# A change to a kernel

A Trainium2 kernel in raw Bass. Each change is traced through the code before it is run; then its result is given, and at the end why.

## The inputs

From the reference program:

~~~python
kernel_name = 'mk_xattn_ffn_d1_seqx_r8_d9a661'
~~~

The reference program's inputs, by name, type and shape:

~~~text
x: float32 [2, 512, 128]
ctx_1024: float32 [2, 32, 128]
L0_xattn_Wq: float32 [128, 128]
L0_xattn_Wk: float32 [128, 128]
L0_xattn_Wv: float32 [128, 128]
L0_xattn_Wo: float32 [128, 128]
L0_xattn_bo: float32 [128]
L0_ffn_centroids: float32 [8, 128]
L0_ffn_gamma: float32 [8, 128]
L0_ffn_beta: float32 [8, 128]
L0_ffn_W1: float32 [8, 512, 128]
L0_ffn_b1: float32 [8, 512]
L0_ffn_W2: float32 [8, 128, 512]
L0_ffn_b2: float32 [8, 128]
~~~

## The kernel

This version passes the check below. Parts that the changes do not touch are left out, as marked.

~~~python
from contextlib import ExitStack
import concourse.bass as bass
from concourse import mybir
F32 = mybir.dt.float32
BF16 = mybir.dt.bfloat16
I32 = mybir.dt.int32
ALU = mybir.AluOpType
ACT = mybir.ActivationFunctionType
X = mybir.AxisListType.X
P = 128
B, T, D = 2, 512, 128
TB = T // P
NT = B * TB
KV = 32
H, HD = 16, 8
HC = P // KV
C = H // HC
E, F = 8, 512
FC = F // P
EPS = 1e-5
SCALE = float(HD) ** -0.5
NEG = -1e37
NS = NT + E - 1
ROW = D + 4
# ... lines 25 to 40 stand in the diff
    ctx = ExitStack()
    with ctx:
        def sb(name, shape, dt=F32):
            return ctx.enter_context(nc.sbuf_tensor(name, shape, dt))
        def sem(name):
            return ctx.enter_context(nc.semaphore(name))
        xs = sb("xs", [P, NT, D])
        xts = sb("xts", [P, NT * P])
        pas = sb("pas", [P, PA_W])
        pbs = sb("pbs", [P, PB_W])
# ... lines 51 to 62 stand in the diff
        wo_ext = pbs[:, PB["wot"]:PB["wot"] + YW]
        desc = cfs[:, CF["desc"]:CF["desc"] + E]
        kblk = sb("kblk", [P, B, H, KV])
        ctx4 = sb("ctx4", [P, B, HC, KV])
        v4 = sb("v4", [P, B, C, VW])
        ms = sb("ms", [P, B, H * KV])
# ... lines 69 to 76 stand in the diff
        nm2 = sb("nm2", [P, B, TB, 2, H], BF16)
        nmt = sb("nmt", [2 * H, B, T], BF16)
        pt = sb("pt", [P, B, C, T])
        rden = sb("rden", [P, B, TB * C, HC])
        o = sb("o", [P, B, T])
        ot = sb("ot", [P, B, T])
# ... lines 83 to 96 stand in the diff
        onesf = sb("onesf", [P, E])
        end = sb("end", [P, 2, E])
        posn = sb("posn", [P, 2, NT, E])
        slot = sb("slot", [P, NT], I32)
        ge = sb("ge", [P, 5, NS + 1, E])
        es = sb("es", [P, 2, NS + 1])
        etab = sb("etab", [P, NS + 1], I32)
        gsel = sb("gsel", [P, NS + 1])
# ... lines 105 to 110 stand in the diff
        fb = sb("fb", [P, 2, D])
        alane = sb("alane", [P, LANES])
# ... lines 113 to 145 stand in the diff
            eng.wait_ge(s_t2, n + 1)
# ... lines 147 to 161 stand in the diff
                    load_tile(sp, i * 4 + j, j)
            for n in range(12, NS):
                load_tile(sp, n, n % LANES)
# ... lines 165 to 178 stand in the diff
                c0 = PA["ctx"] + b * KV
# ... lines 180 to 245 stand in the diff
                if n >= 3:
                    send(n - 3, (n - 3) % LANES)
            for j in range(LANES):
                pool.wait_ge(s_out[j], 16 * ((NS - 1 - j) // LANES + 1))
# ... lines 250 to 295 stand in the diff
        def _(dve):
            chain = [0]
            def link(ins):
                chain[0] += 1
                ins.then_inc(s_dve, 1)
                dve.wait_ge(s_dve, chain[0])
            def stats(b):
                dve.wait_ge(s_x[b], 16)
                for t in range(b * TB, (b + 1) * TB):
                    last = nc.vector.bn_stats(st[:, t, :], xs[:, t, :])
                link(last)
                for t in range(b * TB, (b + 1) * TB):
                    last = nc.vector.bn_aggr(mv[:, t, :], st[:, t, :])
                link(last)
# ... lines 310 to 330 stand in the diff
                    v4[:, b, :, 0:HC * HD], ps[:, 5, b * P:(b + 1) * P].rearrange("p (c n) -> p c n", c=C),
                    cfs[:, CF["vmask"]:CF["vmask"] + HC * HD].unsqueeze(1).to_broadcast([P, C, HC * HD]),
                    ALU.mult).then_inc(s_v4, 1)
            normalise(1)
# ... lines 335 to 342 stand in the diff
                nc.vector.tensor_tensor(nm2[:, b, :, 1, :], nm[:, b, :, :], nm2[:, b, :, 0, :],
# ... lines 344 to 350 stand in the diff
            head_max(1, 0)
            head_max(1, 1)
            shift_rows(0)
            head_max(1, 2)
            head_max(1, 3)
            split(1)
            shift_rows(1)
            for b in range(B):
                dve.wait_ge(s_pv, b + 1)
                pv = ps[:, 4:6, :].rearrange("p a (u n) -> p (a u) n", n=64)
                link(nc.vector.reciprocal(rden[:, b, :, :], pv[:, :, HC * HD:VW]))
                nc.vector.tensor_tensor(
                    o[:, b, :].rearrange("p (u h d) -> p u h d", h=HC, d=HD),
                    pv[:, :, 0:HC * HD].rearrange("p u (h d) -> p u h d", h=HC),
                    rden[:, b, :, :].unsqueeze(3).to_broadcast([P, TB * C, HC, HD]), ALU.mult).then_inc(s_o, 1)
                t = slice(b * TB, (b + 1) * TB)
                yb = 6 if b == 0 else 2
# ... lines 368 to 390 stand in the diff
            link(nc.vector.tensor_tensor_scan(end[:, 0, :], onesf[:, :], cnt[:, 1, :], 0.0, ALU.mult, ALU.add))
            link(nc.vector.tensor_tensor(end[:, 1, :], end[:, 0, :], cnt[:, 1, :], ALU.subtract))
            link(nc.vector.tensor_tensor(posn[:, 0, :, :], rank[:, 0:NT, :],
                                         end[:, 1, :].unsqueeze(1).to_broadcast([P, NT, E]), ALU.add))
# ... lines 395 to 405 stand in the diff
                                         end[:, 0, :].unsqueeze(1).to_broadcast([P, S1, E]), ALU.is_ge))
            link(nc.vector.tensor_reduce(es[:, 0, :], ge[:, 0, :, :], X, ALU.add))
            link(nc.vector.tensor_scalar(es[:, 1, :], es[:, 0, :], float(E - 1), None, ALU.min))
            nc.vector.tensor_copy(etab[:, :], es[:, 1, :]).then_inc(s_etab, 1)
            link(nc.vector.tensor_tensor(ge[:, 1, :, :], es[:, 1, :].unsqueeze(2).to_broadcast([P, S1, E]),
# ... lines 411 to 417 left out
            dve.wait_ge(s_bcast, 1)
            nc.vector.engine_nop().then_inc(s_t2, LANES)
            nc.vector.engine_nop().then_inc(s_fin, LANES)
            nc.vector.engine_nop().then_inc(s_sentout, LANES)
            nc.vector.engine_nop().then_inc(s_zts, CREDIT)
            nc.vector.engine_nop().then_inc(s_hs, CREDIT)
            def scale_shift(n, par):
# ... lines 425 to 437 stand in the diff
                                        b2b[:, bass.ds(e, 1), :].rearrange("p a n -> p (a n)"),
                                        ALU.add).then_inc(s_fb, 1)
                dve.wait_ge(s_fb, n + 1)
                nc.vector.scalar_tensor_tensor(fin[:, lane, :], fb[:, par, :], alane[:, lane:lane + 1],
                                               t2[:, lane, :], ALU.mult, ALU.add).then_inc(s_fin, 1)
            scale_shift(0, 0)
# ... lines 444 to 450 stand in the diff
                ee = [dve.snap(r, min_val=0, max_val=E - 1) for r in regs]
                for j in range(4):
                    s = i * 4 + 2 + j
                    scale_shift(s + 1, (j + 1) % 2)
                    add_bias(s, j % 2, ee[j + 2])
                    finish(i * 4 + j, j % 2, j, ee[j])
            ee = [dve.value_load(etab[0:1, n:n + 1], min_val=0, max_val=E - 1) for n in range(12, NS)]
            add_bias(NS - 1, (NS - 1) % 2, ee[2])
            for n in range(12, NS):
                finish(n, n % 2, n % LANES, ee[n - 12])
        @block.tensor
        def _(pe):
            mm = nc.tensor.matmul
# ... lines 464 to 509 stand in the diff
                n = b * C + c
                if n >= 2:
                    pe.wait_ge(s_exp, n - 1)
                pe.wait_ge(s_nmts, b + 1)
                bank = ps[:, 2 + c % 2, :]
                mm(bank, ms[:, b, c * P:(c + 1) * P], xnt[:, b * T:(b + 1) * T], start=True, stop=False)
                mm(bank[:, 0:KV], causal, identb[0:KV, 0:KV], start=False, stop=False)
                mm(bank, cbs[0:2 * H, CB["spread"] + c * P:CB["spread"] + (c + 1) * P], nmt[:, b, :],
                   start=False, stop=True).then_inc(s_st, 1)
            def weigh(b, c):
                pe.wait_ge(s_exp, b * C + c + 1)
                for k in range(TB):
                    u = k * C + c
                    last = mm(ps[:, 4 + u // 8, (u % 8) * 64:(u % 8) * 64 + VW], pt[:, b, c, k * P:(k + 1) * P],
# ... lines 524 to 545 stand in the diff
            scores(1, 2)
            scores(1, 3)
# ... lines 548 to 569 stand in the diff
            last.then_inc(s_rank, 1)
            def turn(n, par, lane, seen):
# ... lines 572 to 587 stand in the diff
                for c in range(FC):
                    last = mm(ps[:, 4 + par, 0:D], hts[:, par, c * P:(c + 1) * P],
                              w2s[:, bass.ds(e, 1), c * D:(c + 1) * D].rearrange("p a n -> p (a n)"),
# ... lines 591 to 623 stand in the diff
    r = np.arange(P)
    cf[:, CF["ident"]:CF["ident"] + P] = np.eye(P)
    cf[:, CF["center"]:CF["center"] + P] = np.eye(P) - 1.0 / D
    cf[:, CF["hmask"]:CF["hmask"] + H] = r[:, None] // HD == np.arange(H)[None]
# ... lines 628 to 633 left out
    cb = np.zeros((P, CB_W), np.float32)
# ... lines 635 to 637 left out
    rows = np.arange(2 * H)[:, None] % H
# ... lines 639 to 641 left out
def kernel(x, ctx_1024, L0_xattn_Wq, L0_xattn_Wk, L0_xattn_Wv, L0_xattn_Wo, L0_xattn_bo, L0_ffn_centroids,
# ... lines 643 to 647 left out
    def a(v):
        return np.asarray(v)
    cf, cb = constants()
    arrays = {
        "x": np.ascontiguousarray(a(x)),
        "xt": np.ascontiguousarray(a(x).reshape(B * T, D).T),
        "pa": np.ascontiguousarray(np.concatenate([
# ... lines 655 to 664 stand in the diff
    nc = bacc.Bacc("TRN2", target_bir_lowering=False, num_devices=1)
    aps = [nc.dram_tensor(f"in_{k}", v.shape, mb.dt.from_np(v.dtype), kind="ExternalInput").ap()
           for k, v in arrays.items()]
    out = nc.dram_tensor("out", (B, T, D), mb.dt.float32, kind="ExternalOutput").ap()
# ... lines 669 to 671 left out
~~~

## The check

Each version is built for the chip and then run in the instruction-level simulator with its race detector on. The run must end, and the outputs must be finite and agree with the reference within bounds. A version can fail by a data race, a semaphore race, a deadlock, NaN or inf, wrong values, a read of memory that it has not written, or a refusal by the build. The simulator fills memory that was never written with NaN and refuses most reads of bytes that still belong to an earlier tile.

## Change 1, to the kernel above

~~~diff
--- before.py
+++ after.py
@@ -25,16 +25,17 @@
 LANES = 4
 VW = HC * HD + HC
 YW = D + E
+STOK = (0, 1, 5)
 NOBODY = 4096.0
 PA = dict(wk=0, ctx=128, wv=192, wq=320)
 PA_W = 448
-PB = dict(wo=0, wot=128, cen=256, gam=264, bet=272, bo=280)
-PB_W = 281
+PB = dict(wo=0, wot=128, cen=256, gam=264, bet=272, b1=280, bo=312)
+PB_W = 313
 CF = dict(ident=0, gap=128, center=136, hmask=264, vmask=280, ones=312, desc=316, token=324, expert=332, slot=340)
 CF_W = 356
 CB = dict(ident=0, before=128, ones=256, spread=384, causal=896)
 CB_W = 1024
-def xattn_moe(nc, x, xt, pa, pb, cf, cb, b12, w1, w2, out):
+def xattn_moe(nc, x, xt, pa, pb, cf, cb, b2, w1, w2, out):
     rows = nc.dram_tensor("dispatched", [NS * P, ROW], F32, kind="Internal").ap()
     out_rows = out.rearrange("b t d -> (b t) d")
     x_tiles = x.rearrange("b (t p) d -> b p t d", p=P)
@@ -51,12 +52,11 @@
         cfs = sb("cfs", [P, CF_W])
         cbw = sb("cbw", [P, CB_W], mybir.dt.uint16)
         cbs = cbw[:, :].bitcast(BF16)
-        b12s = sb("b12s", [1, E * F + E * D])
+        b2s = sb("b2s", [1, E * D])
         w1s = sb("w1s", [P, E, F])
         w2s = sb("w2s", [P, E, FC * D])
-        b12b = sb("b12b", [P, E * F + E * D])
-        b1b = b12b[:, 0:E * F].rearrange("p (e f) -> p e f", e=E)
-        b2b = b12b[:, E * F:].rearrange("p (e d) -> p e d", e=E)
+        b2b = sb("b2b", [P, E, D])
+        b1t = pbs[:, PB["b1"]:PB["b1"] + E * FC].rearrange("p (e c) -> p e c", e=E)
         ident = cfs[:, 0:P]
         identb = cbs[:, 0:P]
         identc = cfs[:, 0:YW]
@@ -69,8 +69,9 @@
         st = sb("st", [P, NT, 6])
         mv = sb("mv", [P, NT, 2])
         ve = sb("ve", [P, NT])
-        mhalf = sb("mhalf", [P, 2, NT])
+        sd = sb("sd", [P, NT])
         rs = sb("rs", [P, NT])
+        tiny = sb("tiny", [P, 4])
         xn = sb("xn", [P, NT, D])
         xnt = sb("xnt", [P, NT * P])
         nm = sb("nm", [P, B, TB, H])
@@ -83,14 +84,13 @@
         st2 = sb("st2", [P, NT, 6])
         mv2 = sb("mv2", [P, NT, 2])
         u2 = sb("u2", [P, B, 2, TB])
+        sd2 = sb("sd2", [P, B, 2, TB])
         r2 = sb("r2", [P, B, 2, TB])
-        nmr = sb("nmr", [P, B, 3, TB])
+        nmr = sb("nmr", [P, B, TB])
         mx = sb("mx", [P, NT])
         top = sb("top", [P, 3, B, TB, E])
         mx2 = sb("mx2", [P, NT])
         oh = sb("oh", [P, NT + 1, E], BF16)
-        sm = sb("sm", [P, NT])
-        al = sb("al", [P, 2, NT])
         pay = sb("pay", [P, NT, ROW])
         fill = sb("fill", [P, ROW])
         cnt = sb("cnt", [P, 2, E], I32)
@@ -105,6 +105,7 @@
         bsel = sb("bsel", [P, NS + 1])
         zl = sb("zl", [P, LANES, ROW])
         zts = sb("zts", [P, 2, P])
+        w1c = sb("w1c", [P, 2, F])
         hs = sb("hs", [P, 2, F])
         hts = sb("hts", [P, 2, F])
         t2 = sb("t2", [P, LANES, D])
@@ -113,33 +114,25 @@
         idx = sb("idx", [P, NS], I32)
         fin = sb("fin", [P, LANES, D])
         ps = ctx.enter_context(nc.psum_tensor("ps", [P, 8, 512], F32))
+        def sems(names):
+            return [sem(n) for n in names.split()]
         s_x = [sem(f"s_x{b}") for b in range(B)]
-        s_pa, s_pb, s_cf, s_cb, s_xt, s_b12, s_w1, s_w2 = [
-            sem(n) for n in ("s_pa", "s_pb", "s_cf", "s_cb", "s_xt", "s_b12", "s_w1", "s_w2")]
-        s_fill, s_prefill = sem("s_fill"), sem("s_prefill")
-        s_const, s_bcast, s_ctx4 = sem("s_const"), sem("s_bcast"), sem("s_ctx4")
-        s_kt, s_kblk, s_v4p, s_v4, s_vones = sem("s_kt"), sem("s_kblk"), sem("s_v4p"), sem("s_v4"), sem("s_vones")
-        s_cent, s_cents, s_woc, s_wocs = sem("s_cent"), sem("s_cents"), sem("s_woc"), sem("s_wocs")
-        s_m, s_ms = sem("s_m"), sem("s_ms")
-        s_ve, s_rs, s_xn, s_xnt, s_xnts = sem("s_ve"), sem("s_rs"), sem("s_xn"), sem("s_xnt"), sem("s_xnts")
-        s_xb = sem("s_xb")
-        s_stok, s_max, s_split, s_nmt, s_nmts = (
-            sem("s_stok"), sem("s_max"), sem("s_split"), sem("s_nmt"), sem("s_nmts"))
-        s_st, s_exp, s_pv, s_o, s_ot, s_ots, s_y = (
-            sem("s_st"), sem("s_exp"), sem("s_pv"), sem("s_o"), sem("s_ot"), sem("s_ots"), sem("s_y"))
-        s_mv2, s_mx, s_oh, s_sm, s_ex, s_al, s_nmr, s_paya, s_z = (
-            sem("s_mv2"), sem("s_mx"), sem("s_oh"), sem("s_sm"), sem("s_ex"), sem("s_al"), sem("s_nmr"),
-            sem("s_paya"), sem("s_z"))
-        s_rank, s_slot, s_etab, s_gsel, s_sent = (
-            sem("s_rank"), sem("s_slot"), sem("s_etab"), sem("s_gsel"), sem("s_sent"))
-        s_dve, s_pool = sem("s_dve"), sem("s_pool")
+        s_pa, s_pb, s_cf, s_cb, s_xt, s_b2, s_w1, s_w2, s_prefill = sems(
+            "s_pa s_pb s_cf s_cb s_xt s_b2 s_w1 s_w2 s_prefill")
+        s_fill, s_const, s_bcast, s_ctx4, s_kt, s_kblk, s_v4p, s_v4, s_vones = sems(
+            "s_fill s_const s_bcast s_ctx4 s_kt s_kblk s_v4p s_v4 s_vones")
+        s_cent, s_cents, s_woc, s_wocs, s_m, s_ms, s_xb = sems("s_cent s_cents s_woc s_wocs s_m s_ms s_xb")
+        s_ve, s_sd, s_xn, s_xnt, s_xnts = sems("s_ve s_sd s_xn s_xnt s_xnts")
+        s_stok, s_max, s_split, s_nmt, s_nmts = sems("s_stok s_max s_split s_nmt s_nmts")
+        s_st, s_exp, s_pv, s_o, s_ot, s_ots, s_y = sems("s_st s_exp s_pv s_o s_ot s_ots s_y")
+        s_mx, s_oh, s_u2, s_sd2, s_nmr, s_token, s_paya, s_za, s_zd, s_rank, s_slot, s_etab, s_sent = sems(
+            "s_mx s_oh s_u2 s_sd2 s_nmr s_token s_paya s_za s_zd s_rank s_slot s_etab s_sent")
         s_zl = [sem(f"s_zl{j}") for j in range(LANES)]
-        s_zt, s_zts, s_h, s_hs, s_ht, s_hts, s_f, s_fin, s_t2 = (
-            sem("s_zt"), sem("s_zts"), sem("s_h"), sem("s_hs"), sem("s_ht"), sem("s_hts"), sem("s_f"),
-            sem("s_fin"), sem("s_t2"))
-        s_fb, s_sentout = sem("s_fb"), sem("s_sentout")
-        s_yread = sem("s_yread")
+        s_zt, s_zts, s_w1c, s_h, s_hs, s_hts, s_f, s_fb, s_fin, s_t2, s_al = sems(
+            "s_zt s_zts s_w1c s_h s_hs s_hts s_f s_fb s_fin s_t2 s_al")
         s_out = [sem(f"s_out{j}") for j in range(LANES)]
+        s_sentout = sem("s_sentout")
+        s_dve, s_pool = sems("s_dve s_pool")
         CREDIT = 2
         block = ctx.enter_context(nc.Block())
         def load_tile(eng, n, lane):
@@ -147,15 +140,18 @@
             eng.dma_start(zl[:, lane, :], rows[bass.ds(n * P, P), :]).then_inc(s_zl[lane], 16)
         @block.sync
         def _(sp):
-            for b in range(B):
-                sp.dma_start(xs[:, b * TB:(b + 1) * TB, :], x_tiles[b]).then_inc(s_x[b], 16)
+            sp.dma_start(xs[:, 0:TB, :], x_tiles[0]).then_inc(s_x[0], 16)
             sp.dma_start(cfs[:, :], cf).then_inc(s_cf, 16)
+            sp.dma_start(xs[:, TB:, :], x_tiles[1]).then_inc(s_x[1], 16)
+            sp.dma_start(pbs[:, :], pb).then_inc(s_pb, 16)
+            sp.dma_start(xts[:, :], xt).then_inc(s_xt, 16)
             sp.dma_start(cbw[:, :], cb).then_inc(s_cb, 16)
-            sp.dma_start(xts[:, :], xt).then_inc(s_xt, 16)
+            sp.dma_start(b2s[:, :], b2).then_inc(s_b2, 16)
             sp.wait_ge(s_fill, 2)
             sp.dma_start(rows.rearrange("(s p) d -> p s d", p=P),
                          fill[:, :].unsqueeze(1).to_broadcast([P, NS, ROW])).then_inc(s_prefill, 16)
             sp.dma_start(w1s[:, :, :], w1).then_inc(s_w1, 16)
+            sp.dma_start(w2s[:, :, :], w2).then_inc(s_w2, 16)
             sp.wait_ge(s_sent, 16 * NT)
             with sp.Fori(0, 3) as i:
                 for j in range(4):
@@ -165,14 +161,10 @@
         @block.gpsimd
         def _(pool):
             chain = [0]
-            def link(ins):
-                chain[0] += 1
-                ins.then_inc(s_pool, 1)
-                pool.wait_ge(s_pool, chain[0])
-            nc.gpsimd.memset(mhalf[:, :, :], -0.5).then_inc(s_const, 1)
+            nc.gpsimd.memset(tiny[:, :], 1.0).then_inc(s_const, 1)
             nc.gpsimd.memset(fill[:, 0:ROW - 1], 0.0).then_inc(s_fill, 1)
             nc.gpsimd.memset(fill[:, ROW - 1:ROW], NOBODY).then_inc(s_fill, 1)
-            nc.gpsimd.memset(oh[:, NT, :], 0.0).then_inc(s_const, 1)
+            nc.gpsimd.memset(oh[:, NT, :], 0.0)
             nc.gpsimd.memset(onesf[:, :], 1.0).then_inc(s_const, 1)
             pool.wait_ge(s_pa, 16)
             for b in range(B):
@@ -180,66 +172,45 @@
                 last = nc.gpsimd.tensor_copy(ctx4[:, b, :, :],
                                              pas[:, c0:c0 + KV].unsqueeze(1).to_broadcast([P, HC, KV]))
             last.then_inc(s_ctx4, 1)
-            pool.wait_ge(s_const, 1)
-            for b in range(B):
-                t = slice(b * TB, (b + 1) * TB)
-                pool.wait_ge(s_ve, b + 1)
-                nc.gpsimd.tensor_tensor(rs[:, t], ve[:, t], mhalf[:, 0, t], ALU.pow).then_inc(s_rs, 1)
             pool.wait_ge(s_cf, 16)
             nc.gpsimd.tensor_copy(v4[:, :, :, HC * HD:].rearrange("p b c h -> p (b c) h"),
                                   cfs[:, CF["ones"]:CF["ones"] + HC].unsqueeze(1).to_broadcast([P, B * C, HC])
                                   ).then_inc(s_vones, 1)
-            pool.wait_ge(s_b12, 16)
-            nc.gpsimd.partition_broadcast(b12b[:, :], b12s[0:1, :], channels=P).then_inc(s_bcast, 1)
-            nc.gpsimd.tensor_copy(pay[:, :, D + 3:D + 4].rearrange("p t o -> p (t o)"),
-                                  cfs[:, CF["token"]:CF["token"] + NT]).then_inc(s_paya, 1)
-            for b in range(B):
-                t = slice(b * TB, (b + 1) * TB)
-                mean = mv2[:, t, 0]
-                var = mv2[:, t, 1]
-                pool.wait_ge(s_mv2, b + 1)
-                nc.gpsimd.tensor_scalar(u2[:, b, 0, :], var, 1.0, EPS, ALU.mult, ALU.add)
-                link(nc.gpsimd.tensor_scalar(u2[:, b, 1, :], var, 1.0 + EPS, EPS * EPS, ALU.mult, ALU.add))
-                link(nc.gpsimd.tensor_tensor(r2[:, b, :, :], u2[:, b, :, :], mhalf[:, :, 0:TB], ALU.pow))
-                link(nc.gpsimd.tensor_scalar(nmr[:, b, 0, :], r2[:, b, 1, :], -1.0, 1.0, ALU.mult, ALU.mult))
-                nc.gpsimd.tensor_tensor(nmr[:, b, 0, :], nmr[:, b, 0, :], mean, ALU.mult).then_inc(s_nmr, 1)
-                pool.wait_ge(s_mx, b + 1)
-                nc.gpsimd.tensor_tensor(sm[:, t], r2[:, b, 0, :], mx[:, t], ALU.mult).then_inc(s_sm, 1)
-                link(nc.gpsimd.tensor_scalar(nmr[:, b, 1, :], r2[:, b, 0, :], 1.0, 1.0, ALU.mult, ALU.add))
-                link(nc.gpsimd.tensor_tensor(nmr[:, b, 2, :], nmr[:, b, 1, :], r2[:, b, 1, :], ALU.mult))
-                nc.gpsimd.tensor_tensor(pay[:, t, D], nmr[:, b, 2, :], u2[:, b, 1, :], ALU.mult).then_inc(s_paya, 1)
-                nc.gpsimd.tensor_copy(pay[:, t, D + 1], mean).then_inc(s_paya, 1)
+            nc.gpsimd.tensor_copy(pay[:, :, D + 3], cfs[:, CF["token"]:CF["token"] + NT]).then_inc(s_token, 1)
+            pool.wait_ge(s_b2, 16)
+            nc.gpsimd.partition_broadcast(b2b[:, :, :].rearrange("p e d -> p (e d)"), b2s[0:1, :],
+                                          channels=P).then_inc(s_bcast, 1)
             pool.wait_ge(s_prefill, 16)
             pool.wait_ge(s_slot, 1)
-            pool.wait_ge(s_paya, 1 + 2 * B)
-            pool.wait_ge(s_al, B)
-            pool.wait_ge(s_z, NT)
-            for t in range(NT):
-                nc.gpsimd.indirect_dma_start(
-                    out=rows, out_offset=bass.IndirectOffsetOnAxis(ap=slot[:, t:t + 1], axis=0),
-                    in_=pay[:, t, :], in_offset=None).then_inc(s_sent, 16)
+            pool.wait_ge(s_token, 1)
+            for b in range(B):
+                pool.wait_ge(s_paya, b + 1)
+                pool.wait_ge(s_za, b + 1)
+                pool.wait_ge(s_zd, b + 1)
+                for t in range(b * TB, (b + 1) * TB):
+                    nc.gpsimd.indirect_dma_start(
+                        out=rows, out_offset=bass.IndirectOffsetOnAxis(ap=slot[:, t:t + 1], axis=0),
+                        in_=pay[:, t, :], in_offset=None).then_inc(s_sent, 16)
             def add_up(n, lane):
                 zrow = zl[:, lane, :]
                 pool.wait_ge(s_zl[lane], (n // LANES + 1) * 16)
                 pool.wait_ge(s_fin, n + 1)
                 pool.wait_ge(s_zt, n + 1)
+                pool.wait_ge(s_al, n + 1)
                 nc.gpsimd.tensor_copy(idx[:, n:n + 1], zrow[:, D + 3:D + 4]).then_inc(s_pool, 1)
-                nc.gpsimd.tensor_copy(alane[:, lane:lane + 1], zrow[:, D + 2:D + 3]).then_inc(s_pool, 1)
                 nc.gpsimd.tensor_scalar(t2[:, lane, :], zrow[:, 0:D], zrow[:, D:D + 1], zrow[:, D + 1:D + 2],
-                                        ALU.mult, ALU.add).then_inc(s_pool, 1)
-                chain[0] += 3
-                pool.wait_ge(s_pool, chain[0])
-                nc.gpsimd.engine_nop().then_inc(s_t2, 1)
+                                        ALU.mult, ALU.add).then_inc(s_t2, 1)
             def send(n, lane):
-                if n >= LANES - 1:
-                    m = n - (LANES - 1)
-                    pool.wait_ge(s_out[m % LANES], 16 * (m // LANES + 1))
-                    nc.gpsimd.engine_nop().then_inc(s_sentout, 1)
+                pool.wait_ge(s_pool, n + 1)
                 pool.wait_ge(s_fin, n + 1 + LANES)
                 nc.gpsimd.indirect_dma_start(
                     out=out_rows, out_offset=bass.IndirectOffsetOnAxis(ap=idx[:, n:n + 1], axis=0),
                     in_=fin[:, lane, :], in_offset=None, bounds_check=B * T - 1, oob_is_err=False
                 ).then_inc(s_out[lane], 16)
+                if 2 <= n < NS - 2:
+                    m = n - 2
+                    pool.wait_ge(s_out[m % LANES], 16 * (m // LANES + 1))
+                    nc.gpsimd.engine_nop().then_inc(s_sentout, 1)
             for n in range(NS + 3):
                 if n < NS:
                     add_up(n, n % LANES)
@@ -250,46 +221,74 @@
         @block.scalar
         def _(act):
             act.dma_start(pas[:, :], pa).then_inc(s_pa, 16)
-            act.dma_start(pbs[:, :], pb).then_inc(s_pb, 16)
-            act.dma_start(b12s[:, :], b12).then_inc(s_b12, 16)
-            act.dma_start(w2s[:, :, :], w2).then_inc(s_w2, 16)
+            act.wait_ge(s_const, 1)
+            nc.scalar.activation(tiny[:, 1:2], tiny[:, 0:1], ACT.Sqrt)
+            def std(b):
+                act.wait_ge(s_ve, b + 1)
+                t = slice(b * TB, (b + 1) * TB)
+                nc.scalar.activation(sd[:, t], ve[:, t], ACT.Sqrt).then_inc(s_sd, 1)
+            std(0)
             act.wait_ge(s_cent, 1)
-            nc.scalar.copy(cfs[:, CF["gap"]:CF["gap"] + E], ps[:, 6, 0:E]).then_inc(s_cents, 1)
-            for b in range(B):
-                act.wait_ge(s_m, b + 1)
-                nc.scalar.copy(ms[:, b, :], ps[:, b, :]).then_inc(s_ms, 1)
-                act.wait_ge(s_xnt, b + 1)
-                nc.scalar.copy(xnt[:, b * T:(b + 1) * T], ps[:, 2 + b, :]).then_inc(s_xnts, 1)
+            nc.scalar.copy(cfs[:, CF["gap"]:CF["gap"] + E], ps[:, 0, 0:E]).then_inc(s_cents, 1)
+            act.wait_ge(s_m, 1)
+            nc.scalar.copy(ms[:, 0, :], ps[:, 6, :]).then_inc(s_ms, 1)
+            act.wait_ge(s_xnt, 1)
+            nc.scalar.copy(xnt[:, 0:T], ps[:, 2, :]).then_inc(s_xnts, 1)
             act.wait_ge(s_woc, 1)
-            nc.scalar.copy(pbs[:, PB["cen"]:PB["cen"] + E], ps[:, 7, 0:E]).then_inc(s_wocs, 1)
+            nc.scalar.copy(pbs[:, PB["cen"]:PB["cen"] + E], ps[:, 1, 0:E]).then_inc(s_wocs, 1)
+            std(1)
+            act.wait_ge(s_m, 2)
+            nc.scalar.copy(ms[:, 1, :], ps[:, 7, :]).then_inc(s_ms, 1)
+            act.wait_ge(s_xnt, 2)
+            nc.scalar.copy(xnt[:, T:], ps[:, 3, :]).then_inc(s_xnts, 1)
             act.wait_ge(s_xt, 16)
             act.wait_ge(s_pb, 16)
             nc.scalar.activation(xts[:, :], xts[:, :], ACT.Identity, bias=pbs[:, PB["bo"]:PB["bo"] + 1]
                                  ).then_inc(s_xb, 1)
+            nc.scalar.activation(tiny[:, 2:3], tiny[:, 0:1], ACT.Exp)
             for b in range(B):
                 for c in range(C):
                     act.wait_ge(s_st, b * C + c + 1)
                     nc.scalar.activation(pt[:, b, c, :], ps[:, 2 + c % 2, :], ACT.Exp, scale=SCALE).then_inc(s_exp, 1)
+            nc.scalar.activation(tiny[:, 1:2], tiny[:, 0:1], ACT.Sqrt)
             for b in range(B):
                 act.wait_ge(s_ot, b + 1)
                 nc.scalar.copy(ot[:, b, :], ps[:, b, :]).then_inc(s_ots, 1)
+                act.wait_ge(s_u2, b + 1)
+                nc.scalar.activation(sd2[:, b, :, :], u2[:, b, :, :], ACT.Sqrt).then_inc(s_sd2, 1)
                 yb = 6 if b == 0 else 2
                 act.wait_ge(s_nmr, b + 1)
-                act.wait_ge(s_yread, b + 1)
-                for k in range(TB):
-                    t = b * TB + k
-                    y = ps[:, yb + k // 2, (k % 2) * 256:(k % 2) * 256 + D]
-                    nc.scalar.activation(pay[:, t, 0:D], y, ACT.Identity, scale=r2[:, b, 1, k:k + 1],
-                                         bias=nmr[:, b, 0, k:k + 1]).then_inc(s_z, 1)
-                act.wait_ge(s_sm, b + 1)
-                nc.scalar.activation(al[:, 0, b * TB:(b + 1) * TB], sm[:, b * TB:(b + 1) * TB], ACT.Exp,
-                                     scale=-1.0).then_inc(s_ex, 1)
+                for k in range(2):
+                    last = nc.scalar.activation(pay[:, b * TB + k, 0:D], ps[:, yb, k * 256:k * 256 + D], ACT.Identity,
+                                                scale=r2[:, b, 1, k:k + 1], bias=nmr[:, b, k:k + 1])
+                last.then_inc(s_za, 1)
+            nc.scalar.activation(tiny[:, 3:4], tiny[:, 0:1], ACT.Sigmoid)
+            act.wait_ge(s_etab, 1)
+            act.wait_ge(s_w1, 16)
+            def stage(n, par, lane, seen, e, later=True):
+                if later:
+                    act.wait_ge(s_h, n - 1)
+                nc.scalar.copy(w1c[:, par, :], w1s[:, bass.ds(e, 1), :].rearrange("p a n -> p (a n)")
+                               ).then_inc(s_w1c, 1)
+                act.wait_ge(s_zl[lane], seen * 16 + 16)
+                act.wait_ge(s_fin, n + 1)
+                nc.scalar.activation(alane[:, lane:lane + 1], zl[:, lane, D + 2:D + 3], ACT.Sigmoid).then_inc(s_al, 1)
             def relu(n, par):
-                act.wait_ge(s_ht, n + 1)
-                nc.scalar.activation(hts[:, par, :], ps[:, 2 + par, :], ACT.Relu).then_inc(s_hts, 1)
+                act.wait_ge(s_hs, n + 1 + CREDIT)
+                act.wait_ge(s_f, n + 1)
+                nc.scalar.activation(hts[:, par, :], hs[:, par, :], ACT.Relu).then_inc(s_hts, 1)
+            for n in range(2):
+                e = act.value_load(etab[0:1, n:n + 1], min_val=0, max_val=E - 1)
+                stage(n, n, n, 0, e, later=False)
+            regs = [act.alloc_register(name=f"act_expert{k}") for k in range(4)]
             with act.Fori(0, 3) as i:
+                act.load(regs, etab[0:1, bass.ds(i * 4 + 2, 4)])
+                ee = [act.snap(r, min_val=0, max_val=E - 1) for r in regs]
                 for j in range(4):
+                    stage(i * 4 + 2 + j, j % 2, (2 + j) % LANES, i + (2 + j) // LANES, ee[j])
                     relu(i * 4 + j, j % 2)
+            e = act.value_load(etab[0:1, NS - 1:NS], min_val=0, max_val=E - 1)
+            stage(NS - 1, 0, (NS - 1) % LANES, (NS - 1) // LANES, e)
             for n in range(12, NS):
                 relu(n, n % 2)
         @block.vector
@@ -310,21 +309,24 @@
                 t = slice(b * TB, (b + 1) * TB)
                 nc.vector.tensor_scalar(ve[:, t], mv[:, t, 1], EPS, None, ALU.add).then_inc(s_ve, 1)
             def normalise(b):
-                dve.wait_ge(s_rs, b + 1)
+                dve.wait_ge(s_sd, b + 1)
+                link(nc.vector.reciprocal(rs[:, b * TB:(b + 1) * TB], sd[:, b * TB:(b + 1) * TB]))
                 for t in range(b * TB, (b + 1) * TB):
                     last = nc.vector.tensor_scalar(xn[:, t, :], xs[:, t, :], mv[:, t, 0:1], rs[:, t:t + 1],
                                                    ALU.subtract, ALU.mult)
                 last.then_inc(s_xn, 1)
-            stats(0)
-            dve.wait_ge(s_cf, 16)
-            dve.wait_ge(s_kt, 1)
-            for b in range(B):
+            def spread_keys(b):
                 nc.vector.tensor_tensor(
                     kblk[:, b, :, :], ps[:, 4, b * KV:(b + 1) * KV].unsqueeze(1).to_broadcast([P, H, KV]),
                     cfs[:, CF["hmask"]:CF["hmask"] + H].unsqueeze(2).to_broadcast([P, H, KV]),
                     ALU.mult).then_inc(s_kblk, 1)
+            stats(0)
+            dve.wait_ge(s_cf, 16)
+            dve.wait_ge(s_kt, 1)
+            spread_keys(0)
+            normalise(0)
+            spread_keys(1)
             stats(1)
-            normalise(0)
             dve.wait_ge(s_v4p, 1)
             for b in range(B):
                 nc.vector.tensor_tensor(
@@ -335,8 +337,8 @@
             def head_max(b, k):
                 n = b * TB + k
                 dve.wait_ge(s_stok, n + 1)
-                return nc.vector.tensor_reduce(nm[:, b, k, :], ps[:, n % 2, :].rearrange("p (h k) -> p h k", h=H),
-                                               X, ALU.max, negate=True).then_inc(s_max, 1)
+                nc.vector.tensor_reduce(nm[:, b, k, :], ps[:, STOK[n % 3], :].rearrange("p (h k) -> p h k", h=H),
+                                        X, ALU.max, negate=True).then_inc(s_max, 1)
             def split(b):
                 dve.wait_ge(s_max, (b + 1) * TB)
                 link(nc.vector.tensor_copy(nm2[:, b, :, 0, :], nm[:, b, :, :]))
@@ -344,7 +346,8 @@
                                         ALU.subtract).then_inc(s_split, 1)
             def shift_rows(b):
                 dve.wait_ge(s_nmt, b + 1)
-                nc.vector.tensor_copy(nmt[:, b, :], ps[0:2 * H, 4 + b, 0:T // 2].bitcast(BF16)).then_inc(s_nmts, 1)
+                nc.vector.tensor_copy(nmt[:, b, :], ps[0:2 * H, 4, b * (T // 2):(b + 1) * (T // 2)].bitcast(BF16)
+                                      ).then_inc(s_nmts, 1)
             for k in range(TB):
                 head_max(0, k)
             split(0)
@@ -368,23 +371,40 @@
                 ys = ps[:, yb:yb + 2, :].rearrange("p a (t n) -> p (a t) n", t=2)
                 dve.wait_ge(s_y, b + 1)
                 for k in range(TB):
-                    nc.vector.bn_stats(st2[:, b * TB + k, :], ys[:, k, 0:D])
+                    last = nc.vector.bn_stats(st2[:, b * TB + k, :], ys[:, k, 0:D])
                 sc = ys[:, :, D:YW]
                 nc.vector.tensor_reduce(mx[:, t], sc, X, ALU.max).then_inc(s_mx, 1)
                 dve.wait_ge(s_mx, b + 1)
-                nc.vector.tensor_tensor(top[:, 0, b, :, :], sc, mx[:, t].unsqueeze(2).to_broadcast([P, TB, E]),
-                                        ALU.is_equal).then_inc(s_yread, 1)
-                dve.wait_ge(s_yread, b + 1)
-                for k in range(TB):
-                    last = nc.vector.bn_aggr(mv2[:, b * TB + k, :], st2[:, b * TB + k, :])
-                last.then_inc(s_mv2, 1)
+                for k in range(TB):
+                    nc.vector.bn_aggr(mv2[:, b * TB + k, :], st2[:, b * TB + k, :])
+                link(nc.vector.tensor_tensor(top[:, 0, b, :, :], sc, mx[:, t].unsqueeze(2).to_broadcast([P, TB, E]),
+                                             ALU.is_equal))
+                nc.vector.tensor_scalar(u2[:, b, 0, :], mv2[:, t, 1], EPS, None, ALU.add)
+                nc.vector.tensor_scalar(u2[:, b, 1, :], mv2[:, t, 1], 1.0 + EPS, EPS * EPS, ALU.mult,
+                                        ALU.add).then_inc(s_u2, 1)
                 descb = desc.unsqueeze(1).to_broadcast([P, TB, E])
                 link(nc.vector.tensor_tensor(top[:, 1, b, :, :], top[:, 0, b, :, :], descb, ALU.mult))
                 link(nc.vector.tensor_reduce(mx2[:, t], top[:, 1, b, :, :], X, ALU.max))
                 nc.vector.tensor_tensor(oh[:, t, :], descb, mx2[:, t].unsqueeze(2).to_broadcast([P, TB, E]),
                                         ALU.is_equal).then_inc(s_oh, 1)
+                dve.wait_ge(s_sd2, b + 1)
+                link(nc.vector.reciprocal(r2[:, b, :, :], sd2[:, b, :, :]))
+                nc.vector.scalar_tensor_tensor(nmr[:, b, :], mv2[:, t, 0], -1.0, r2[:, b, 1, :], ALU.mult,
+                                               ALU.mult).then_inc(s_nmr, 1)
+                def payload():
+                    for k in range(2, TB):
+                        last = nc.vector.tensor_scalar(pay[:, b * TB + k, 0:D], ys[:, k, 0:D],
+                                                       mv2[:, b * TB + k, 0:1], r2[:, b, 1, k:k + 1],
+                                                       ALU.subtract, ALU.mult)
+                    last.then_inc(s_zd, 1)
+                    nc.vector.scalar_tensor_tensor(pay[:, t, D], r2[:, b, 0, :], 1.0, sd2[:, b, 1, :], ALU.add,
+                                                   ALU.mult)
+                    nc.vector.tensor_copy(pay[:, t, D + 1], mv2[:, t, 0])
+                    nc.vector.tensor_tensor(pay[:, t, D + 2], r2[:, b, 0, :], mx[:, t], ALU.mult).then_inc(s_paya, 1)
+                if b == 0:
+                    payload()
             dve.wait_ge(s_rank, 1)
-            dve.wait_ge(s_const, 3)
+            dve.wait_ge(s_const, 2)
             rank = ps[:, 5, 0:(NT + 1) * E].rearrange("p (t e) -> p t e", e=E)
             link(nc.vector.tensor_scalar(cnt[:, 0, :], rank[:, NT, :], float(P - 1), None, ALU.add))
             link(nc.vector.tensor_scalar(cnt[:, 1, :], cnt[:, 0, :], -P, None, ALU.bitwise_and))
@@ -395,11 +415,7 @@
             link(nc.vector.tensor_tensor(posn[:, 1, :, :], posn[:, 0, :, :], oh[:, 0:NT, :], ALU.mult))
             with nc.allow_low_precision("whole numbers below 2^11"):
                 nc.vector.tensor_reduce(slot[:, :], posn[:, 1, :, :], X, ALU.add).then_inc(s_slot, 1)
-            for b in range(B):
-                t = slice(b * TB, (b + 1) * TB)
-                dve.wait_ge(s_ex, b + 1)
-                link(nc.vector.tensor_scalar(al[:, 1, t], al[:, 0, t], 1.0, None, ALU.add))
-                nc.vector.reciprocal(pay[:, t, D + 2], al[:, 1, t]).then_inc(s_al, 1)
+            payload()
             S1 = NS + 1
             link(nc.vector.tensor_tensor(ge[:, 0, :, :],
                                          cfs[:, CF["slot"]:CF["slot"] + S1].unsqueeze(2).to_broadcast([P, S1, E]),
@@ -425,13 +441,16 @@
                 dve.wait_ge(s_zt, n + 1)
                 nc.vector.tensor_scalar(zts[:, par, :], ps[:, 6 + par, 0:P], gsel[:, bass.ds(n, 1)],
                                         bsel[:, bass.ds(n, 1)], ALU.mult, ALU.add).then_inc(s_zts, 1)
-            def add_bias(n, par, e):
+            def add_bias(n, par, e, later=True):
                 dve.wait_ge(s_h, n + 1)
-                nc.vector.tensor_tensor(hs[:, par, :], ps[:, par, :],
-                                        b1b[:, bass.ds(e, 1), :].rearrange("p a n -> p (a n)"),
-                                        ALU.add).then_inc(s_hs, 1)
+                if later:
+                    dve.wait_ge(s_hts, n - 1)
+                nc.vector.tensor_tensor(hs[:, par, :].rearrange("p (c n) -> p c n", c=FC),
+                                        ps[:, par, :].rearrange("p (c n) -> p c n", c=FC),
+                                        b1t[:, bass.ds(e, 1), :].rearrange("p a c -> p (a c)").unsqueeze(2)
+                                        .to_broadcast([P, FC, P]), ALU.add).then_inc(s_hs, 1)
             def finish(n, par, lane, e):
-                dve.wait_ge(s_f, n + 1)
+                dve.wait_ge(s_f, n + 1 + CREDIT)
                 dve.wait_ge(s_t2, n + 1 + LANES)
                 dve.wait_ge(s_sentout, n + 1)
                 nc.vector.tensor_tensor(fb[:, par, :], ps[:, 4 + par, 0:D],
@@ -444,7 +463,7 @@
             for s in range(2):
                 scale_shift(s + 1, (s + 1) % 2)
                 e = dve.value_load(etab[0:1, s:s + 1], min_val=0, max_val=E - 1)
-                add_bias(s, s % 2, e)
+                add_bias(s, s % 2, e, later=False)
             regs = [dve.alloc_register(name=f"dve_expert{k}") for k in range(6)]
             with dve.Fori(0, 3) as i:
                 dve.load(regs, etab[0:1, bass.ds(i * 4, 6)])
@@ -464,46 +483,53 @@
             pe.wait_ge(s_pa, 16)
             mm(ps[:, 4, 0:B * KV], pas[:, 0:P], pas[:, PA["ctx"]:PA["ctx"] + B * KV],
                start=True, stop=True).then_inc(s_kt, 1)
+            pe.wait_ge(s_cf, 16)
+            pe.wait_ge(s_pb, 16)
+            mm(ps[:, 0, 0:E], cfs[:, CF["center"]:CF["center"] + P], pbs[:, PB["cen"]:PB["cen"] + E],
+               start=True, stop=True).then_inc(s_cent, 1)
+            def fold_keys(b):
+                pe.wait_ge(s_kblk, b + 1)
+                mm(ps[:, 6 + b, :], pas[:, PA["wq"]:PA["wq"] + P], kblk[:, b, :, :].rearrange("p h k -> p (h k)"),
+                   start=True, stop=True).then_inc(s_m, 1)
+            def turn_x(b):
+                pe.wait_ge(s_xn, b + 1)
+                for k in range(TB):
+                    last = nc.tensor.transpose(ps[:, 2 + b, k * P:(k + 1) * P], xn[:, b * TB + k, :], ident)
+                last.then_inc(s_xnt, 1)
+            fold_keys(0)
+            turn_x(0)
+            pe.wait_ge(s_cents, 1)
+            mm(ps[:, 1, 0:E], pbs[:, PB["wo"]:PB["wo"] + P], cfs[:, CF["gap"]:CF["gap"] + E],
+               start=True, stop=True).then_inc(s_woc, 1)
+            fold_keys(1)
             pe.wait_ge(s_ctx4, 1)
             for b in range(B):
-                last = mm(ps[:, 5, b * P:(b + 1) * P],
-                          ctx4[:, b, :, :].rearrange("p r k -> p (r k)"),
+                last = mm(ps[:, 5, b * P:(b + 1) * P], ctx4[:, b, :, :].rearrange("p r k -> p (r k)"),
                           pas[:, PA["wv"]:PA["wv"] + P], start=True, stop=True)
             last.then_inc(s_v4p, 1)
-            pe.wait_ge(s_cf, 16)
-            pe.wait_ge(s_pb, 16)
-            mm(ps[:, 6, 0:E], cfs[:, CF["center"]:CF["center"] + P], pbs[:, PB["cen"]:PB["cen"] + E],
-               start=True, stop=True).then_inc(s_cent, 1)
-            for b in range(B):
-                pe.wait_ge(s_kblk, b + 1)
-                mm(ps[:, b, :], pas[:, PA["wq"]:PA["wq"] + P], kblk[:, b, :, :].rearrange("p h k -> p (h k)"),
-                   start=True, stop=True).then_inc(s_m, 1)
-                pe.wait_ge(s_xn, b + 1)
-                for k in range(TB):
-                    last = nc.tensor.transpose(ps[:, 2 + b, k * P:(k + 1) * P], xn[:, b * TB + k, :], ident)
-                last.then_inc(s_xnt, 1)
-            pe.wait_ge(s_cents, 1)
-            mm(ps[:, 7, 0:E], pbs[:, PB["wo"]:PB["wo"] + P], cfs[:, CF["gap"]:CF["gap"] + E],
-               start=True, stop=True).then_inc(s_woc, 1)
             pe.wait_ge(s_cb, 16)
             causal = cbs[0:KV, CB["causal"]:CB["causal"] + P]
             def scores(b, k):
                 n = b * TB + k
+                bank = ps[:, STOK[n % 3], :]
                 pe.wait_ge(s_ms, b + 1)
                 pe.wait_ge(s_xnts, b + 1)
-                if n < 2:
-                    pe.wait_ge(s_ms, n + 1)
-                else:
-                    pe.wait_ge(s_max, n - 1)
-                last = mm(ps[:, n % 2, :], xnt[:, n * P:(n + 1) * P], ms[:, b, :], start=True, stop=k > 0)
+                if n == 1:
+                    pe.wait_ge(s_wocs, 1)
+                if n == 2:
+                    pe.wait_ge(s_v4, B)
+                if n >= 3:
+                    pe.wait_ge(s_max, n - 2)
+                last = mm(bank, xnt[:, n * P:(n + 1) * P], ms[:, b, :], start=True, stop=k > 0)
                 if k == 0:
-                    last = mm(ps[:, n % 2, :].rearrange("p (c n) -> p c n", c=C), identb[0:KV, :],
+                    last = mm(bank.rearrange("p (c n) -> p c n", c=C), identb[0:KV, :],
                               causal.unsqueeze(1).to_broadcast([KV, C, P]), start=False, stop=True)
                 last.then_inc(s_stok, 1)
             def shift_cols(b):
                 pe.wait_ge(s_split, b + 1)
                 for k in range(TB):
-                    last = nc.tensor.transpose(ps[0:2 * H, 4 + b, k * 64:(k + 1) * 64].bitcast(BF16),
+                    c0 = b * (T // 2) + k * 64
+                    last = nc.tensor.transpose(ps[0:2 * H, 4, c0:c0 + 64].bitcast(BF16),
                                                nm2[:, b, k, :, :].rearrange("p a h -> p (a h)"), identb)
                 last.then_inc(s_nmt, 1)
             def scores_t(b, c):
@@ -524,22 +550,27 @@
                               v4[:, b, c, :], start=True, stop=True)
                 if c == C - 1:
                     last.then_inc(s_pv, 1)
-            def project(b):
+            def y_of(b, k):
+                return ps[:, (6 if b == 0 else 2) + k // 2, (k % 2) * 256:(k % 2) * 256 + YW]
+            def residual(b):
+                for k in range(TB):
+                    mm(y_of(b, k), xts[:, (b * TB + k) * P:(b * TB + k + 1) * P], identc, start=k % 2 == 0,
+                       stop=False, skip_group_check=True)
+            def turn_o(b):
                 pe.wait_ge(s_o, b + 1)
                 for k in range(TB):
                     last = nc.tensor.transpose(ps[:, b, k * P:(k + 1) * P], o[:, b, k * P:(k + 1) * P], ident)
                 last.then_inc(s_ot, 1)
-                yb = 6 if b == 0 else 2
-                pe.wait_ge(s_xb, 1)
-                pe.wait_ge(s_wocs, 1)
+            def project(b):
                 pe.wait_ge(s_ots, b + 1)
                 for k in range(TB):
-                    y = ps[:, yb + k // 2, (k % 2) * 256:(k % 2) * 256 + YW]
-                    mm(y, xts[:, (b * TB + k) * P:(b * TB + k + 1) * P], identc, start=True, stop=False)
-                    last = mm(y, ot[:, b, k * P:(k + 1) * P], wo_ext, start=False, stop=True)
+                    last = mm(y_of(b, k), ot[:, b, k * P:(k + 1) * P], wo_ext, start=False, stop=True,
+                              skip_group_check=True)
                 last.then_inc(s_y, 1)
-            for k in range(TB):
+            for k in range(3):
                 scores(0, k)
+            turn_x(1)
+            scores(0, 3)
             scores(1, 0)
             scores(1, 1)
             shift_cols(0)
@@ -548,22 +579,27 @@
             for c in range(C):
                 scores_t(0, c)
             shift_cols(1)
-            pe.wait_ge(s_v4, B)
+            pe.wait_ge(s_xb, 1)
+            pe.wait_ge(s_ms, B)
+            residual(0)
             pe.wait_ge(s_vones, 1)
             pe.wait_ge(s_nmts, B)
             for c in range(C):
                 scores_t(1, c)
                 weigh(0, c)
+            turn_o(0)
+            weigh(1, 0)
+            weigh(1, 1)
             project(0)
-            pe.wait_ge(s_o, 1)
-            for c in range(C):
-                weigh(1, c)
+            weigh(1, 2)
+            weigh(1, 3)
+            residual(1)
+            turn_o(1)
             project(1)
             pe.wait_ge(s_oh, B)
-            pe.wait_ge(s_const, 3)
-            pe.wait_ge(s_o, B)
+            pe.wait_ge(s_const, 2)
             rank = ps[:, 5, 0:(NT + 1) * E].rearrange("p (t e) -> p t e", e=E)
-            mm(rank, cbs[:, CB["before"]:CB["before"] + P], oh[:, :, :], start=True, stop=False)
+            mm(rank, cbs[:, CB["before"]:CB["before"] + P], oh[:, :, :], start=True, stop=False).then_inc(s_f, CREDIT)
             for t in range(NT):
                 last = mm(rank[:, t + 1:, :], cbs[:, CB["ones"]:CB["ones"] + P],
                           oh[:, t:t + 1, :].to_broadcast([P, NT - t, E]), start=False, stop=t == NT - 1)
@@ -572,16 +608,14 @@
                 pe.wait_ge(s_zl[lane], seen * 16 + 16)
                 pe.wait_ge(s_zts, n + 1)
                 nc.tensor.transpose(ps[:, 6 + par, 0:P], zl[:, lane, 0:D], ident).then_inc(s_zt, 1)
-            def first(n, par, e):
+            def first(n, par):
+                pe.wait_ge(s_w1c, n + 1)
                 pe.wait_ge(s_zts, n + 1 + CREDIT)
                 pe.wait_ge(s_hs, n + 1)
-                mm(ps[:, par, :], zts[:, par, :], w1s[:, bass.ds(e, 1), :].rearrange("p a n -> p (a n)"),
-                   start=True, stop=True).then_inc(s_h, 1)
-            def turn_h(n, par):
-                pe.wait_ge(s_hs, n + 1 + CREDIT)
                 for c in range(FC):
-                    last = nc.tensor.transpose(ps[:, 2 + par, c * P:(c + 1) * P], hs[:, par, c * P:(c + 1) * P], ident)
-                last.then_inc(s_ht, 1)
+                    last = mm(ps[:, par, c * P:(c + 1) * P], w1c[:, par, c * P:(c + 1) * P], zts[:, par, :],
+                              start=True, stop=True)
+                last.then_inc(s_h, 1)
             def second(n, par, e):
                 pe.wait_ge(s_hts, n + 1)
                 pe.wait_ge(s_fin, n + 1 + LANES - 2)
@@ -591,33 +625,25 @@
                               start=c == 0, stop=c == FC - 1)
                 last.then_inc(s_f, 1)
             pe.wait_ge(s_etab, 1)
-            pe.wait_ge(s_w1, 16)
             pe.wait_ge(s_w2, 16)
             turn(0, 0, 0, 0)
             turn(1, 1, 1, 0)
-            e = pe.value_load(etab[0:1, 0:1], min_val=0, max_val=E - 1)
-            first(0, 0, e)
+            first(0, 0)
             turn(2, 0, 2, 0)
-            e = pe.value_load(etab[0:1, 1:2], min_val=0, max_val=E - 1)
-            first(1, 1, e)
-            turn_h(0, 0)
-            regs = [pe.alloc_register(name=f"pe_expert{k}") for k in range(6)]
+            first(1, 1)
+            regs = [pe.alloc_register(name=f"pe_expert{k}") for k in range(4)]
             with pe.Fori(0, 3) as i:
-                pe.load(regs, etab[0:1, bass.ds(i * 4, 6)])
+                pe.load(regs, etab[0:1, bass.ds(i * 4, 4)])
                 ee = [pe.snap(r, min_val=0, max_val=E - 1) for r in regs]
                 for j in range(4):
                     s = i * 4 + 2 + j
                     turn(s + 1, (j + 1) % 2, (3 + j) % LANES, i + (3 + j) // LANES)
-                    first(s, j % 2, ee[j + 2])
-                    turn_h(s - 1, (j + 1) % 2)
+                    first(s, j % 2)
                     second(s - 2, j % 2, ee[j])
             ee = [pe.value_load(etab[0:1, n:n + 1], min_val=0, max_val=E - 1) for n in range(12, NS)]
-            first(14, 0, ee[2])
-            turn_h(13, 1)
-            second(12, 0, ee[0])
-            turn_h(14, 0)
-            second(13, 1, ee[1])
-            second(14, 0, ee[2])
+            first(NS - 1, 0)
+            for n in range(12, NS):
+                second(n, n % 2, ee[n - 12])
 def constants():
     import numpy as np
     cf = np.zeros((P, CF_W), np.float32)
@@ -655,10 +681,10 @@
             a(L0_xattn_Wk).T, a(ctx_1024).reshape(B * KV, D).T, a(L0_xattn_Wv).T, a(L0_xattn_Wq)], axis=1)),
         "pb": np.ascontiguousarray(np.concatenate([
             a(L0_xattn_Wo), a(L0_xattn_Wo).T, a(L0_ffn_centroids).T, a(L0_ffn_gamma).T, a(L0_ffn_beta).T,
-            a(L0_xattn_bo)[:, None]], axis=1)),
+            a(L0_ffn_b1).reshape(E * FC, P).T, a(L0_xattn_bo)[:, None]], axis=1)),
         "cf": cf,
         "cb": cb,
-        "b12": np.ascontiguousarray(np.concatenate([a(L0_ffn_b1).reshape(1, -1), a(L0_ffn_b2).reshape(1, -1)], axis=1)),
+        "b2": np.ascontiguousarray(a(L0_ffn_b2).reshape(1, -1)),
         "w1": np.ascontiguousarray(a(L0_ffn_W1).transpose(2, 0, 1)),
         "w2": np.ascontiguousarray(a(L0_ffn_W2).reshape(E, D, FC, P).transpose(3, 0, 2, 1).reshape(P, E, FC * D)),
     }
~~~

### Trace

1. Hunks in order.
- Constants: `STOK`, `PB` gains `b1` (280..311), `bo` moves to 312. `b12` becomes `b2`.
- Buffers: `b12s`/`b12b` shrink to `b2s`/`b2b`; `b1t`, `sd`, `tiny`, `sd2`, `w1c` are new; `mhalf`, `sm`, `al` go.
- Semaphores are regrouped; `s_sd`, `s_u2`, `s_sd2`, `s_za`, `s_zd`, `s_token`, `s_w1c` are new; `s_gsel` and others are gone.
- Sync: DMAs reordered, `pbs` and `w2s` moved here.
- Pool: pow chains removed, dispatch per batch, `add_up`/`send` rewritten.
- Scalar: square roots, half the payload, `stage`, `relu` from `hs`.
- Vector: reciprocals, `payload`, transposed bias add.
- Tensor: banks rearranged, `residual`, `turn_o`, `project`, transposed `first`, no `turn_h`.
- Host: `pb`, `b2`.

2. Opening banks. kt is in bank 4, cent in 0, fold_keys in 6 and 7, turn_x in 2 and 3, woc in 1, v4p in 5. `scores` uses 0, 1, 5. n=0 on bank 0 comes after `s_cents`; n=1 waits `s_wocs`; n=2 waits `s_v4` at 2, when both reads of bank 5 are done. For n=3, `s_max` ≥ 1 frees bank 0; n=5 needs 3, so head_max 0..2 are over; n=7 needs 5 and reuses bank 1 from n=4. Each count is exact.

3. Can the opening deadlock? Vector: stats(0), spread_keys(0), normalise(0) on `s_sd` 1, spread_keys(1), stats(1), v4 masks, normalise(1) on `s_sd` 2. Scalar: std(0), cents, ms0, xnt0, wocs, std(1), ms1, xnt1. Tensor: fold_keys(0), turn_x(0), woc, fold_keys(1), v4p, scores 0..2, turn_x(1), scores 3. std(1) needs stats(1), which needs only x and `spread_keys(1)`. turn_x(1) needs normalise(1), fed by std(1). No cycle.

4. Do both halves of `shift_cols` sharing bank 4 collide with the Vector read? `shift_cols(1)` writes columns 256.. while `shift_rows(0)` reads columns 0..255, and the Trainium skill says two engines on one bank and quadrant collide whatever the columns. Tensor issues `scores_t(0, c)` first, each with `pe.wait_ge(s_nmts, b + 1)`, so the b=0 read is over. `weigh(0, 0)` into bank 4 follows `s_nmts` ≥ B. The first use follows `s_kblk` 2 in `fold_keys(1)`. Ordered throughout.

5. Accumulation of y. `residual(0)` on bank 6: k=0 with start writes 0..135, k=1 without start writes 256..391. The Trainium skill says the first matmul's flag clears the bits of the whole bank in those quadrants, so k=1 overwrites and both bits end set. `project` then adds to both. Between them only banks 0, 2, 3, 4, 5 see a start. For b=1, banks 2 and 3 are free because `weigh(1, 3)` waited `s_exp` 8. `s_ms` B frees banks 6 and 7. `xts` is covered by `s_xb`, `gap` by `s_cents`, `cen` by `s_wocs`.

6. Removed waits. The old `pe.wait_ge(s_o, 1)` is now inside `turn_o(0)`, before `weigh(1, 0)`; `s_o` 2 is in `turn_o(1)`, before rank in bank 5. `s_v4` B was met at n=2. All are retained elsewhere.

7. LayerNorm payload. `u2` is var+eps and var(1+eps)+eps²; `sd2` is the root, `r2` its reciprocal; `nmr` is −mean·r2. `pay` D is (r2₀+1)·sd2₁, the old product (1+r2₀)·r2₁·u2₁. D+2 is the logit, turned into a weight by Sigmoid, the same as 1/(1+exp(−sm)). Scalar reads bank `yb` (k=0,1) after `s_nmr`; Vector's remaining reads are k=2,3 in bank `yb`+1; its earlier reads of `yb` ended before `nmr`. No collision. `bn_aggr` reads `st2` after the `s_mx` wait; `mv2` is covered by the link on `top`.

8. Late `payload()`: it closes over b, t, ys. After the loop b=1 and the printed lines rebind none of them, so it writes tiles 4..7 and gives `s_zd` 2 and `s_paya` 2. Pool waits b+1 on each, and `s_za` is one per batch. Tensor's later writes use banks 0, 1, 4..7, not 3.

9. Expert stage, handshakes. `stage(n)` waits `s_h` n−1: first(n−2) is done with `w1c[par]`. n=2 needs 1, n=14 needs 13. `alane` waits `s_fin` n+1 with credit 4: finish(n−4). `relu(n)` waits `s_f` n+1; rank gives 2, so n=0,1 pass and n=2 needs second(0). `finish` now adds CREDIT. `add_bias(n)` waits `s_hts` n−1: relu(n−2) has left `hs[par]`. Lane and seen: i=0, j=2 gives n=4, lane 0, seen 1; stage(14) has lane 2, seen 3. Correct.

10. Is `zl` overwritten while Scalar reads D+2? `load_tile` waits `s_t2` n+1, so add_up(n−4), which waited `s_al` n−3, has finished. Closed. Vector's `alane` read follows the same path through `s_t2`.

11. Pool counts. `s_pool` is n+1 after add_up(n), and send(n) waits exactly that for `idx`. `s_sentout` grows in send(2)..send(12) for m=0..10; finish(14) needs 15 = 4+11. finish(n) needs send(n−2), which follows add_up(n+1), which needs stage(n+1) and turn(n+1). These precede second(n) on their queues, and `finish(n-3)` is earlier on Vector. No loop.

12. Transposed FFN. `first` has stationary `w1c` chunk [D, 128] and moving `zts` [D, tokens], giving feature-by-token; `b1t[p, e, c]` is b1[e, 128c+p] from the host reshape. `second` uses the chunk as stationary, so tokens come out on partitions. `pb` concatenates 128+128+8+8+8+32+1 = 313. Matches.

13. Memory and small items. `b12b`+`b12s` lose about 32 KiB per partition, `w1c` adds 4 KiB. The `oh[:, NT, :]` memset has lost its increment, but onesf follows it on Pool, each core works in order, and waits are for 2. `tiny` is memset before use. Lines 411 to 417 of the old code are left out; whether they use `s_gsel` is not visible.

14. Weighing: nothing printed fails. The riskiest new access is the shared bank 4 in `shift_cols(1)`, closed by `pe.wait_ge(s_nmts, b + 1)` in `scores_t(0, c)`; next is the open y groups, closed by the bank-wide clear. The forecast is a pass.

Verdict before the run: it passes the check (chance of passing: 77 in 100).

### Result

The version passed the check.

## Why change 1 passed

A near version failed with a semaphore race:

~~~text
SemaphoreRace: Pool (I-137) waits for semaphore $149 s_paya >= 2, which can be met by Pool (I-131) (incremented it to 1) and also by DVE (I-729) (incremented it to 3): on hardware the wait may pass after either.
~~~

From that version to this one (the hunks that bear on the fault; 7 others are left out):

~~~diff
--- before.py
+++ after.py
@@ -126,6 +126,6 @@
         s_stok, s_max, s_split, s_nmt, s_nmts = sems("s_stok s_max s_split s_nmt s_nmts")
         s_st, s_exp, s_pv, s_o, s_ot, s_ots, s_y = sems("s_st s_exp s_pv s_o s_ot s_ots s_y")
-        s_mx, s_oh, s_u2, s_sd2, s_nmr, s_paya, s_z, s_rank, s_slot, s_etab, s_sent = sems(
-            "s_mx s_oh s_u2 s_sd2 s_nmr s_paya s_z s_rank s_slot s_etab s_sent")
+        s_mx, s_oh, s_u2, s_sd2, s_nmr, s_token, s_paya, s_za, s_zd, s_rank, s_slot, s_etab, s_sent = sems(
+            "s_mx s_oh s_u2 s_sd2 s_nmr s_token s_paya s_za s_zd s_rank s_slot s_etab s_sent")
         s_zl = [sem(f"s_zl{j}") for j in range(LANES)]
         s_zt, s_zts, s_w1c, s_h, s_hs, s_hts, s_f, s_fb, s_fin, s_t2, s_al = sems(
@@ -177,5 +177,5 @@
                                   cfs[:, CF["ones"]:CF["ones"] + HC].unsqueeze(1).to_broadcast([P, B * C, HC])
                                   ).then_inc(s_vones, 1)
-            nc.gpsimd.tensor_copy(pay[:, :, D + 3], cfs[:, CF["token"]:CF["token"] + NT]).then_inc(s_paya, 1)
+            nc.gpsimd.tensor_copy(pay[:, :, D + 3], cfs[:, CF["token"]:CF["token"] + NT]).then_inc(s_token, 1)
             pool.wait_ge(s_b2, 16)
             nc.gpsimd.partition_broadcast(b2b[:, :, :].rearrange("p e d -> p (e d)"), b2s[0:1, :],
@@ -183,7 +183,9 @@
             pool.wait_ge(s_prefill, 16)
             pool.wait_ge(s_slot, 1)
+            pool.wait_ge(s_token, 1)
             for b in range(B):
-                pool.wait_ge(s_paya, 2 + b)
-                pool.wait_ge(s_z, (b + 1) * 2)
+                pool.wait_ge(s_paya, b + 1)
+                pool.wait_ge(s_za, b + 1)
+                pool.wait_ge(s_zd, b + 1)
                 for t in range(b * TB, (b + 1) * TB):
                     nc.gpsimd.indirect_dma_start(
~~~

The change splits dispatch by batch, so Pool must know which batch's payload is ready, and here, where each increment is 1, a count says that only if each increment it leaves out is ordered after the wait or after the increments it counts. Now `s_paya` is raised only by Vector, on the last write of each `payload()`. The Trainium skill describes VectorE as strict FIFO, so `pool.wait_ge(s_paya, b + 1)` means batch b. The token column has its own `s_token`, waited once by `pool.wait_ge(s_token, 1)`.

The near version had the token `tensor_copy` raise `s_paya` too and waited for `2 + b`. Its message names that wait at 2, which Pool's increment or Vector's later one can meet. Two Vector increments could reach 2 before the copy completes, and the scatter reads `pay[:, t, :]`, column D + 3 included. The copy preceding the wait on Pool is no completion, as the Trainium skill says for a sequencer wait. Moving that increment to `s_token` is what removes the ambiguity. The rule that a wait must not be met by an increment it does not count, ordered neither after the wait nor after the increments it counts, comes from the message and the check.

The kernel before the change also raised `s_paya` from several instructions, all on Pool, but waited for `1 + 2 * B`, which is all five increments. The chip was not run.

The trace in hindsight. Step 8 came nearest to the decisive point: Pool waits b+1 on each semaphore and `s_za` has one increment per batch. It did not ask who else raises `s_paya`, nor why the token has its own semaphore, so the near version's hazard was not closed on the page. Steps 4 and 5 close bank 4 and the open y groups with real lines: `s_nmts` before `shift_cols(1)`, and the bank-wide clear. Step 13 left open lines 411 to 417 and `s_gsel`; the build and run passing settle that no missing name is met there.

To carry over. When one wait for all contributions is split into waits per batch, list every instruction that increments each semaphore. If an increment that a wait does not count can meet it in place of a counted one, and is ordered neither after that wait nor after the increments it counts, a partial count does not tell which of them has finished.
